# A change to a kernel

A Trainium2 kernel in raw Bass. Each change is traced through the code before it is run; then its result is given, and at the end why.

## The inputs

From the reference program:

~~~python
kernel_name = 'mk_lm_tower_d1_tok_ids1024_r4_3a3f6a'
~~~

The reference program's inputs, by name, type and shape:

~~~text
x: int32 [4, 512]
L0_tok_W: float32 [50257, 256]
L0_attn_Wq: float32 [256, 256]
L0_attn_bq: float32 [256]
L0_attn_Wk: float32 [256, 256]
L0_attn_bk: float32 [256]
L0_attn_Wv: float32 [256, 256]
L0_attn_bv: float32 [256]
L0_attn_Wo: float32 [256, 256]
L0_attn_bo: float32 [256]
L0_ffn_W_qkv: float32 [256, 768]
L0_ffn_b_qkv: float32 [768]
L0_ffn_W_gate: float32 [256, 8]
L0_ffn_b_gate: float32 [8]
L0_ffn_W_experts: float32 [8, 256, 256]
L0_ffn_b_experts: float32 [8, 256]
~~~

## The kernel

This version passes the check below. Parts that the changes do not touch are left out, as marked.

~~~python
from contextlib import ExitStack
import numpy as np
import concourse.bass as bass
from concourse import mybir
F32 = mybir.dt.float32
BF16 = mybir.dt.bfloat16
I32 = mybir.dt.int32
U32 = mybir.dt.uint32
ALU = mybir.AluOpType
ACT = mybir.ActivationFunctionType
AX = mybir.AxisListType
P = 128
B = 4
T = 512
NT = T // P
D = 256
NC = D // P
H = 16
HD = D // H
G = 4
GH = H // G
E = 8
TOP_K = 2
PARTS = 3
K_OF_Q = (3, 2, 1)
NB = sum(K_OF_Q)
SHIFT_ROW = NB * HD
KROWS = SHIFT_ROW + 2
VW = 32
UNITS = G * NT
LEAD = (7, 6)
EPS = 1e-5
NEG = -1.0e38
SCALE = float(HD) ** -0.5
TWO_ONES = float(np.array([0x3F803F80], np.uint32).view(np.float32)[0])
LOCAL, FULL = 0, 1
SMAX_TILES = (2, 4)
EXPS = (1, 2)
PAIRS = NT * E // 4
BESIDE = [0, 4, 4, 4, 4, 4, 4, 0, 0]
BIAS_PAIR = 2
FIRST_SHIFT = 2
def at(b, per_batch, k):
    return b * per_batch + k
def expert_bank(s):
    return 2 * (s // E) + s % 2, s % E // 2, (s + 2) % 4
def ahead_of(kind, b, u, more):
    head = u + LEAD[kind]
    if head < H:
        return [(kind, b, SMAX_TILES[kind] * head + i) for i in range(SMAX_TILES[kind])]
    if kind == FULL and more:
        first, end = (-(-SMAX_TILES[LOCAL] * LEAD[LOCAL] * (head - H + j) // LEAD[FULL]) for j in (0, 1))
        return [(LOCAL, b + 1, k) for k in range(first, end)]
    return []
def tower(nc, x, tok_w, wq, bq, wk, bk, wv, bv, wo, bo, wqkv, bqkv, wg, bg, wexp, bexp, out):
    with ExitStack() as ctx:
        def sb(name, shape, dt=F32):
            return ctx.enter_context(nc.sbuf_tensor(name, shape, dt))
        def sem(name):
            return ctx.enter_context(nc.semaphore(name))
        def both(name):
            return [sem(f"local_{name}"), sem(f"full_{name}")]
        ids = sb("ids", [P, B * NT], I32)
        h = sb("h", [P, B * NT, D])
        h2 = sb("h2", [P, NT, D])
        y = h2
# ... lines 67 to 82 left out
        QS = [sb(f"QS{k}", [P, H, T], BF16) for k in (0, 1)]
        KS = [sb(f"KS{k}", [P, H, T], BF16) for k in (0, 1)]
        VS = [sb(f"VS{k}", [P, NT, H, VW]) for k in (0, 1)]
        prob = sb("prob", [P, 2, GH, T])
        OT = sb("OT", [P, T])
        AO = xn[FULL]
        AOT = xT[FULL]
        AF = sb("AF", [P, NT, GH * HD])
# ... lines 91 to 114 left out
        before = sb("before", [P, E, E])
        rank = sb("rank", [P, NT, E])
        comb = sb("comb", [P, NT, E])
        SC = [ctx.enter_context(nc.psum_tensor(f"SC{i}", [P, T], F32)) for i in (0, 1)]
        ST = ctx.enter_context(nc.psum_tensor("ST", [P, 4, T], F32))
        OB = ctx.enter_context(nc.psum_tensor("OB", [P, T], F32))
        X = ctx.enter_context(nc.psum_tensor("X", [P, T], F32))
# ... lines 122 to 125 left out
        scratch = [nc.dram_tensor(f"scratch{k}", [4, HD, PARTS, 8, T], BF16).ap() for k in (0, 1)]
        s_ids = sem("ids_loaded")
        s_first = sem("first_rows_gathered")
        s_gather = sem("other_rows_gathered")
        s_w = sem("qkv_weights_loaded")
        s_w2 = sem("other_weights_loaded")
        s_const = sem("constants_set")
        s_zero = sem("zeros_set")
        s_ones = sem("ones_set")
        s_stats = both("stats")
        s_join = both("halves_joined")
# ... lines 137 to 143 left out
        s_part1 = both("part1")
        s_rest = both("rest")
        s_part2 = both("part2")
        s_part3 = both("part3")
        s_v_ps = both("v_in_psum")
        s_v = both("v")
        s_written = both("parts_written")
        s_stacked = [both("stacked_low"), both("stacked_high")]
        s_sc_ps = both("row_scores")
        s_max = both("maxima")
# ... lines 154 to 157 left out
        s_shrow = both("shift_rows")
        s_st_ps = both("transposed_scores")
        s_prob = both("probabilities")
        s_pv = both("unit_times_v")
        s_OT = both("OT")
        s_OT_ps = both("OT_turned")
        s_rden = both("reciprocals")
        s_norm = both("group_normalised")
        s_hb = sem("bo_added")
        s_ao_ps = sem("AO_turned")
        s_ao = sem("AOT")
        s_wo_ps = sem("projected")
        s_h2 = sem("h2")
        s_gate_ps = sem("gate_in_psum")
        s_gs = sem("gate_steps")
        s_gexp = sem("gate_exp")
        s_comb = sem("comb")
        s_comb_ps = sem("comb_turned")
        s_combT = sem("combT")
        s_eb_ps = sem("expert_bias_in_psum")
        s_y0 = sem("y_begun")
        s_moe_ps = sem("expert_in_psum")
        s_moe = sem("expert_added")
        s_yadd = sem("attention_added")
        s_out = sem("output_written")
        GATE_STEPS = 9
        QK_LOADS, OTHER_LOADS = 9, 12
        STACK_LOADS = 16 * 2 * PARTS
        block = ctx.enter_context(nc.Block())
        @block.sync
        def _(sp):
            sp.dma_start(ids[:, :], x).then_inc(s_ids, 16)
            for dst, src in ((w_q, wq), (w_k, wk), (w_v, wv)):
                sp.dma_start(dst[:, :, :], src.rearrange("(c p) n -> p c n", p=P)).then_inc(s_w, 16)
            for j, src in enumerate((bq, bk)):
                for c in range(NC):
                    sp.dma_start(qk_bias[LOCAL][:, j, c:c + 1], src[c * P:(c + 1) * P].unsqueeze(1)).then_inc(s_w, 16)
            for dst, src in ((v_bias[LOCAL], bv), (o_bias, bo)):
                sp.dma_start(dst[:, :], src.rearrange("(a n) -> a n", a=1).to_broadcast([P, D])).then_inc(s_w, 16)
            sp.dma_start(w_o[:, :, :], wo.rearrange("(c p) n -> p c n", p=P)).then_inc(s_w2, 16)
            sp.dma_start(w_qkv[:, :, :], wqkv.rearrange("(c p) n -> p c n", p=P)).then_inc(s_w2, 16)
# ... lines 199 to 210 left out
            def stack(kind, b, m):
# ... lines 212 to 218 left out
                for a, n in enumerate(K_OF_Q):
# ... lines 220 to 222 left out
                    for dst, src in ((QS, q[:, a:a + 1].to_broadcast([HD, n, 8 * T])), (KS, k[:, 0:n])):
                        sp.dma_start(dst[kind][rows, heads, :].rearrange("r n t -> r (n t)"), src)\
                            .then_inc(s_stacked[m][kind], 16)
            def shift_rows(kind, b, g):
                sp.wait_ge(s_shT[kind], at(b, G, g + 1))
                for j in range(2):
                    sp.dma_start(QS[kind][SHIFT_ROW + j:SHIFT_ROW + j + 1, g * GH:(g + 1) * GH, :],
                                 shiftT[kind][j * GH:(j + 1) * GH, :]).then_inc(s_shrow[kind], 16)
            out_v = out.rearrange("b (w p) d -> b p w d", p=P)
            def row(b, more):
                for g in range(1, G):
                    shift_rows(LOCAL, b, g)
                if more:
                    stack(LOCAL, b + 1, 0)
                for m in range(NC):
                    stack(FULL, b, m)
                if more:
                    stack(LOCAL, b + 1, 1)
                for g in range(G):
                    shift_rows(FULL, b, g)
                if more:
                    shift_rows(LOCAL, b + 1, 0)
                sp.wait_ge(s_yadd, at(b, G, G))
                sp.dma_start(out_v[b], y[:, :, :]).then_inc(s_out, 16)
# ... lines 247 to 256 left out
        def _(pool):
            pool.memset(minus_half[:, :], -0.5).then_inc(s_zero, 1)
            pool.memset(eps[:, :], EPS).then_inc(s_zero, 1)
            pool.memset(ident[:, :], 0.0).then_inc(s_zero, 1)
            pool.memset(ident_bf[:, :], 0.0).then_inc(s_zero, 1)
            pool.memset(mask_q[:, :], 0.0).then_inc(s_zero, 1)
            pool.memset(mask_k[:, :], 0.0).then_inc(s_zero, 1)
            pool.memset(before[:, :, :], 1.0).then_inc(s_zero, 1)
            def gather(t):
                pool.indirect_dma_start(
                    h[:, t, :], None, tok_w,
                    bass.IndirectOffsetOnAxis(ap=ids[:, t:t + 1].bitcast(U32), axis=0),
                ).then_inc(s_first if t < NT else s_gather, 16)
            pool.wait_ge(s_ids, 16)
            for t in range(NT):
                gather(t)
            pool.wait_ge(s_zero, 7)
            for m in (ident, ident_bf):
                pool.affine_select(out=m[:, :], in_=m[:, :], compare_op=ALU.not_equal, fill=1.0, base=0,
                                   pattern=[[-1, P]], channel_multiplier=1).then_inc(s_const, 1)
            pool.affine_select(out=mask_q[:, :], in_=mask_q[:, :], compare_op=ALU.is_ge, fill=NEG, base=0,
                               pattern=[[-1, P]], channel_multiplier=1).then_inc(s_const, 1)
            pool.affine_select(out=mask_k[:, :], in_=mask_k[:, :], compare_op=ALU.is_ge, fill=NEG, base=0,
                               pattern=[[1, P]], channel_multiplier=-1).then_inc(s_const, 1)
            pool.affine_select(out=before[:, :, :], in_=before[:, :, :], compare_op=ALU.is_gt, fill=0.0,
                               base=0, pattern=[[1, E], [-1, E]], channel_multiplier=0).then_inc(s_const, 1)
            def inv_std(kind, b):
                pool.wait_ge(s_mv[kind], at(b, 2, 2))
                pool.tensor_tensor(var_eps[:, :], var[kind][:, :], eps[:, :], ALU.add)\
                    .then_inc(s_eps[kind], 1)
                pool.wait_ge(s_eps[kind], at(b, 1, 1))
                pool.tensor_tensor(rstd[kind][:, :], var_eps[:, :], minus_half[:, :], ALU.pow)\
                    .then_inc(s_rstd[kind], 1)
            def third_part(kind, b, i):
                pool.wait_ge(s_part2[kind], at(b, 4, i + 1))
                pool.tensor_tensor(parts[kind][:, i, 2, :], rest[kind][:, i % 2, :], parts[kind][:, i, 1, :],
                                   ALU.subtract).then_inc(s_part3[kind], 1)
            def add_bo(b):
                pool.wait_ge(s_xn[LOCAL], at(b, NT, NT))
                for t in range(NT):
                    pool.tensor_tensor(h[:, b * NT + t, :], h[:, b * NT + t, :], o_bias[:, :], ALU.add)\
                        .then_inc(s_hb, 1)
            def row(b, more):
                if more:
                    inv_std(LOCAL, b + 1)
                    for i in (0, 1):
                        third_part(LOCAL, b + 1, i)
                inv_std(FULL, b)
                if more:
                    for i in (2, 3):
                        third_part(LOCAL, b + 1, i)
                for i in range(4):
                    third_part(FULL, b, i)
                if more:
                    add_bo(b + 1)
                for g in range(G):
                    pool.wait_ge(s_norm[FULL], at(b, G, g + 1))
                    pool.wait_ge(s_moe, at(b, NT * E, NT * E))
                    part = y[:, :, g * GH * HD:(g + 1) * GH * HD]
                    pool.tensor_tensor(part, part, AF[:, :, :], ALU.add).then_inc(s_yadd, 1)
            inv_std(LOCAL, 0)
            for i in range(4):
                third_part(LOCAL, 0, i)
            for t in range(NT, B * NT):
                gather(t)
            pool.wait_ge(s_w, 16 * QK_LOADS)
            add_bo(0)
            with pool.Fori(0, B - 1) as b:
                row(b, True)
            row(B - 1, False)
        @block.scalar
        def _(act):
            def first_part(kind, b, i):
                act.wait_ge(s_qk_ps[kind], at(b, 4, i + 1))
                act.activation(parts[kind][:, i, 0, :], qk_bank[kind][i], ACT.Identity,
                               bias=qk_bias[kind][:, i % 2, i // 2:i // 2 + 1]).then_inc(s_part1[kind], 1)
            def second_part(kind, b, i):
                act.wait_ge(s_rest[kind], at(b, 4, i + 1))
                act.copy(parts[kind][:, i, 1, :], rest[kind][:, i % 2, :]).then_inc(s_part2[kind], 1)
            def copy_AO(b, c):
                act.wait_ge(s_ao_ps, at(b, NC, c + 1))
                act.copy(AOT[:, c, :], ST[:, c, :]).then_inc(s_ao, 1)
            def copy_shift(kind, b, g):
                act.wait_ge(s_shT_ps[kind], at(b, G, g + 1))
                if g > 0:
                    act.wait_ge(s_shrow[kind], at(b, 32 * G, 32 * g))
                act.copy(shiftT[kind][:, :], X_bf[0:2 * GH, 0:T]).then_inc(s_shT[kind], 1)
            def copy_OT(kind, b, g):
                act.wait_ge(s_pv[kind], at(b, UNITS, NT * (g + 1)))
                if g > 0:
                    act.wait_ge(s_OT_ps[kind], at(b, G, g))
                elif kind == FULL:
                    act.wait_ge(s_OT_ps[LOCAL], at(b, G, G))
                act.copy(OT[:, :], OB[:, :]).then_inc(s_OT[kind], 1)
            def exps(kind, b, u):
                slot = u % 2
                if u >= 2:
                    act.wait_ge(s_pv[kind], at(b, UNITS, u - 1))
                elif kind == FULL:
                    act.wait_ge(s_pv[LOCAL], at(b, UNITS, UNITS))
                for e in range(EXPS[kind]):
                    n = EXPS[kind] * u + e
                    act.wait_ge(s_st_ps[kind], at(b, EXPS[kind] * UNITS, n + 1))
                    if kind == FULL:
                        dst, src = prob[:, slot, 2 * e:2 * e + 2, :], ST[:, 2 * e:2 * e + 2, :]
                    else:
                        w = 2 * P if u % NT < NT - 1 else P
                        dst, src = prob[:, slot, :, 0:w], ST_local[:, 4 * slot:4 * slot + 4, 0:w]
                    act.activation(dst, src, ACT.Exp, scale=SCALE).then_inc(s_prob[kind], 1)
            def slots(kind, b, more):
                for u in range(UNITS):
                    exps(kind, b, u)
                    if u % 4 == 1 + kind and u < 12:
                        copy_shift(kind, b, u // 4 + 1)
                    if u == 14 and kind == FULL and more:
                        copy_shift(LOCAL, b + 1, 0)
                    if u % 4 == 0 and u > 0:
                        copy_OT(kind, b, u // 4 - 1)
                copy_OT(kind, b, G - 1)
            def row(b, more):
                slots(LOCAL, b, more)
                copy_AO(b, 0)
                if more:
                    first_part(LOCAL, b + 1, 0)
                    first_part(LOCAL, b + 1, 1)
                copy_AO(b, 1)
                if more:
                    second_part(LOCAL, b + 1, 0)
                    second_part(LOCAL, b + 1, 1)
                    first_part(LOCAL, b + 1, 2)
                    first_part(LOCAL, b + 1, 3)
                for c in range(NC):
                    act.wait_ge(s_xT_ps[FULL], at(b, NC, c + 1))
                    act.copy(xT[FULL][:, c, :], xT_bank[FULL][c]).then_inc(s_xT[FULL], 1)
                if more:
                    second_part(LOCAL, b + 1, 2)
                    second_part(LOCAL, b + 1, 3)
                act.wait_ge(s_gs, at(b, GATE_STEPS, 3))
                act.activation(gexp[:, :, :], logit[:, :, :], ACT.Exp).then_inc(s_gexp, 1)
                for m in range(NC):
                    first_part(FULL, b, 2 * m)
                    first_part(FULL, b, 2 * m + 1)
                    second_part(FULL, b, 2 * m)
                    second_part(FULL, b, 2 * m + 1)
                act.wait_ge(s_comb_ps, at(b, 1, 1))
                act.copy(combT[:, :], X[0:E, :]).then_inc(s_combT, 1)
                copy_shift(FULL, b, 0)
                slots(FULL, b, more)
            act.wait_ge(s_w, 16 * QK_LOADS)
            for m in range(NC):
                first_part(LOCAL, 0, 2 * m)
# ... lines 408 to 416 left out
        def _(dve):
            def row_stats(kind, b, t):
                src = h[:, b * NT + t, :] if kind == LOCAL else h2[:, t, :]
                dve.bn_stats(stats[:, t, :], src).then_inc(s_stats[kind], 1)
            def mean_var(kind, b):
                dve.wait_ge(s_stats[kind], at(b, NT, NT))
                mean_e, sq_e, mean_o, sq_o = (stats[:, :, j] for j in (1, 2, 4, 5))
                dve.tensor_tensor(apart[:, :], mean_e, mean_o, ALU.subtract).then_inc(s_join[kind], 1)
                dve.tensor_tensor(mean[kind][:, :], mean_e, mean_o, ALU.add).then_inc(s_join[kind], 1)
                dve.tensor_tensor(var[kind][:, :], sq_e, sq_o, ALU.add).then_inc(s_join[kind], 1)
                dve.wait_ge(s_join[kind], at(b, 4, 3))
                dve.scalar_tensor_tensor(out=apart[:, :], in0=apart[:, :], scalar=0.25, in1=apart[:, :],
                                         op0=ALU.mult, op1=ALU.mult).then_inc(s_join[kind], 1)
                dve.tensor_scalar(mean[kind][:, :], mean[kind][:, :], 0.5, None, ALU.mult).then_inc(s_mv[kind], 1)
                dve.wait_ge(s_join[kind], at(b, 4, 4))
                dve.scalar_tensor_tensor(out=var[kind][:, :], in0=var[kind][:, :], scalar=1.0 / D, in1=apart[:, :],
                                         op0=ALU.mult, op1=ALU.add).then_inc(s_mv[kind], 1)
            def norm_apply(kind, b):
                dve.wait_ge(s_rstd[kind], at(b, 1, 1))
                for t in range(NT):
                    src = h[:, b * NT + t, :] if kind == LOCAL else h2[:, t, :]
                    dve.tensor_scalar(xn[kind][:, t, :], src, mean[kind][:, t:t + 1], rstd[kind][:, t:t + 1],
                                      ALU.subtract, ALU.mult).then_inc(s_xn[kind], 1)
            def copy_x(b):
                for c in range(NC):
                    dve.wait_ge(s_xT_ps[LOCAL], at(b, NC, c + 1))
                    dve.tensor_copy(xT[LOCAL][:, c, :], xT_bank[LOCAL][c]).then_inc(s_xT[LOCAL], 1)
            def leave_rest(kind, b, i):
                dve.wait_ge(s_part1[kind], at(b, 4, i + 1))
                if i >= 2:
                    dve.wait_ge(s_part3[kind], at(b, 4, i - 1))
                dve.scalar_tensor_tensor(out=rest[kind][:, i % 2, :], in0=qk_bank[kind][i],
                                         scalar=qk_bias[kind][:, i % 2, i // 2:i // 2 + 1],
                                         in1=parts[kind][:, i, 0, :], op0=ALU.add, op1=ALU.subtract)\
                    .then_inc(s_rest[kind], 1)
            def store_v(kind, b, j):
                dve.wait_ge(s_v_ps[kind], at(b, 2, j + 1))
                dve.tensor_tensor(VS[kind][:, 2 * j:2 * j + 2, :, 0:HD],
                                  SC[j][:, :].rearrange("p (t n d) -> p t n d", t=2, n=H),
                                  v_bias[kind][:, :].rearrange("p (o n d) -> p o n d", o=1, n=H)
                                  .to_broadcast([P, 2, H, HD]), ALU.add).then_inc(s_v[kind], 1)
            def maxima(kind, b, k):
                n = SMAX_TILES[kind]
                head, i = k // n, k % n
                dve.wait_ge(s_sc_ps[kind], at(b, n * H, k + 1))
                if kind == FULL:
                    dve.tensor_reduce(neg_max[FULL][:, i, head:head + 1], SC[k % 2][:, :], AX.X, ALU.max,
                                      negate=True).then_inc(s_max[kind], 1)
                else:
                    dve.tensor_reduce(neg_max[LOCAL][:, 2 * i:2 * i + 2, head],
                                      SC[k % 2][:, :].rearrange("p (w k) -> p w k", w=2), AX.X, ALU.max,
                                      negate=True).then_inc(s_max[kind], 1)
                if (k + 1) % (n * GH) == 0:
                    g = head // GH
                    own = neg_max[kind][:, :, g * GH:(g + 1) * GH]
                    dve.wait_ge(s_max[kind], at(b, n * H, k + 1))
                    if g > 0:
                        dve.wait_ge(s_shT_ps[kind], at(b, G, g))
                    dve.tensor_copy(shift[kind][:, :, 0:GH], own).then_inc(s_sh1[kind], 1)
                    dve.wait_ge(s_sh1[kind], at(b, G, g + 1))
                    dve.tensor_tensor(shift[kind][:, :, GH:2 * GH], own, shift[kind][:, :, 0:GH], ALU.subtract)\
                        .then_inc(s_sh[kind], 1)
            def normalise(kind, b, g):
                dve.wait_ge(s_OT_ps[kind], at(b, G, g + 1))
                o = X[:, :].rearrange("p (t i v) -> p t i v", t=NT, i=GH)
                dve.reciprocal(rden[:, :, :], o[:, :, :, HD]).then_inc(s_rden[kind], 1)
                dve.wait_ge(s_rden[kind], at(b, G, g + 1))
                if kind == FULL and g > 0:
                    dve.wait_ge(s_yadd, at(b, G, g))
                dst = AF[:, :, :] if kind == FULL else AO[:, :, g * GH * HD:(g + 1) * GH * HD]
                for t in range(NT):
                    last = dve.tensor_tensor(dst[:, t, :].rearrange("p (i d) -> p i d", i=GH), o[:, t, :, 0:HD],
                                             rden[:, t, :].unsqueeze(2).to_broadcast([P, GH, HD]), ALU.mult)
                last.then_inc(s_norm[kind], 1)
            def slots(kind, b, more):
                for u in range(UNITS):
                    if u % 4 == 2 - 2 * kind and u >= 6:
                        normalise(kind, b, u // 4 - 1 - kind)
                    for step in ahead_of(kind, b, u, more):
                        maxima(*step)
                    if kind == LOCAL and more and u == 9:
                        for t in range(NT):
                            row_stats(LOCAL, b + 1, t)
                        mean_var(LOCAL, b + 1)
                    if kind == LOCAL and more and u == 11:
                        norm_apply(LOCAL, b + 1)
                    if kind == LOCAL and more and u == 13:
                        copy_x(b + 1)
                for g in range(G - 1 - kind, G):
                    normalise(kind, b, g)
            def gate_step(b, ins, k):
                ins.then_inc(s_gs, 1)
                dve.wait_ge(s_gs, at(b, GATE_STEPS, k))
            def gate_logits(b):
                def step(ins, k):
                    gate_step(b, ins, k)
                dve.wait_ge(s_gate_ps, at(b, 1, 1))
                step(dve.tensor_tensor(logit[:, :, :], X[:, 0:NT * E].rearrange("p (t e) -> p t e", t=NT),
                                       gate_bias[:, :].unsqueeze(1).to_broadcast([P, NT, E]), ALU.add), 1)
                step(dve.tensor_reduce(neg_top[:, :], logit[:, :, :], AX.X, ALU.max, negate=True), 2)
                step(dve.tensor_tensor(logit[:, :, :], logit[:, :, :],
                                       neg_top[:, :].unsqueeze(2).to_broadcast([P, NT, E]), ALU.add), 3)
            def gate_weights(b):
                def step(ins, k):
                    gate_step(b, ins, k)
                dve.wait_ge(s_gexp, at(b, 1, 1))
                step(dve.tensor_reduce(gden[:, :], gexp[:, :, :], AX.X, ALU.add), 4)
                dve.reciprocal(grec[:, :], gden[:, :])
                by_e = gexp[:, :, :].unsqueeze(3).to_broadcast([P, NT, E, E])
                by_j = gexp[:, :, :].unsqueeze(2).to_broadcast([P, NT, E, E])
                dve.tensor_tensor(above[:, :, :, :], by_j, by_e, ALU.is_gt)
                step(dve.tensor_tensor(equal[:, :, :, :], by_j, by_e, ALU.is_equal), 5)
                step(dve.tensor_tensor(equal[:, :, :, :], equal[:, :, :, :],
                                       before[:, :, :].unsqueeze(1).to_broadcast([P, NT, E, E]), ALU.mult), 6)
                step(dve.tensor_tensor(above[:, :, :, :], above[:, :, :, :], equal[:, :, :, :], ALU.add), 7)
                step(dve.tensor_reduce(rank[:, :, :], above[:, :, :, :], AX.X, ALU.add), 8)
                step(dve.scalar_tensor_tensor(out=rank[:, :, :], in0=rank[:, :, :], scalar=TOP_K - 0.5,
                                              in1=gexp[:, :, :], op0=ALU.is_lt, op1=ALU.mult), 9)
                dve.tensor_tensor(comb[:, :, :], rank[:, :, :],
                                  grec[:, :].unsqueeze(2).to_broadcast([P, NT, E]), ALU.mult).then_inc(s_comb, 1)
            def add_biases(b, n):
                dve.wait_ge(s_moe, at(b, NT * E, n))
                for j in range(2):
                    dve.wait_ge(s_eb_ps, at(b, 2, j + 1))
                    src = (OB, X)[j][:, :].rearrange("p (t n) -> p t n", t=2)
                    dve.tensor_tensor(y[:, 2 * j:2 * j + 2, :], src, y[:, 2 * j:2 * j + 2, :], ALU.add)\
                        .then_inc(s_y0, 1)
            def add_expert(b, n):
                s = 2 * (n // 4) + n % 2
                t, j, bank = expert_bank(s)
                e = 2 * j + n % 4 // 2
                if n % 4 < 2:
                    dve.wait_ge(s_moe_ps, at(b, NT * E // 2, s + 1))
                if n == 0:
                    dve.wait_ge(s_comb, at(b, 1, 1))
                elif n == 4 * BIAS_PAIR:
                    dve.wait_ge(s_y0, at(b, 2, 2))
                elif n % (2 * E) >= 2:
                    dve.wait_ge(s_moe, at(b, NT * E, n - 1))
                dve.scalar_tensor_tensor(out=y[:, t, :], in0=ST[:, bank, (e % 2) * D:(e % 2 + 1) * D],
                                         scalar=comb[:, t, e:e + 1], in1=y[:, t, :],
                                         op0=ALU.mult, op1=ALU.add).then_inc(s_moe, 1)
            def row(b, more):
                slots(LOCAL, b, more)
                if more:
                    leave_rest(LOCAL, b + 1, 0)
                    leave_rest(LOCAL, b + 1, 1)
                dve.wait_ge(s_hb, at(b, NT, NT))
                dve.wait_ge(s_out, at(b, 16, 1))
                for j in range(2):
                    dve.wait_ge(s_wo_ps, at(b, 2, j + 1))
                    dve.tensor_tensor(h2[:, 2 * j:2 * j + 2, :],
                                      ST[:, j, :].rearrange("p (t n) -> p t n", t=2),
                                      h[:, bass.ds(b * NT + 2 * j, 2), :], ALU.add).then_inc(s_h2, 1)
                    dve.wait_ge(s_h2, at(b, 2, j + 1))
                    row_stats(FULL, b, 2 * j)
                    row_stats(FULL, b, 2 * j + 1)
                mean_var(FULL, b)
                if more:
                    store_v(LOCAL, b + 1, 0)
                norm_apply(FULL, b)
                if more:
                    leave_rest(LOCAL, b + 1, 2)
                    leave_rest(LOCAL, b + 1, 3)
                    store_v(LOCAL, b + 1, 1)
                gate_logits(b)
                for i in range(4):
                    leave_rest(FULL, b, i)
                gate_weights(b)
                for j in range(2):
                    store_v(FULL, b, j)
                k = 0
                for q in range(PAIRS + 1):
                    if q == BIAS_PAIR + 1:
                        add_biases(b, 4 * (q - 1))
                    adds = range(4 * (q - 1), 4 * q) if q > 0 else range(0)
                    for i in range(max(len(adds), BESIDE[q])):
                        if i < len(adds):
                            add_expert(b, adds[i])
                        if i < BESIDE[q]:
                            maxima(FULL, b, k)
                            k += 1
                slots(FULL, b, more)
            def set_ones(k):
                dve.memset(KS[k][SHIFT_ROW:KROWS, :, :].bitcast(F32), TWO_ONES).then_inc(s_ones, 1)
                dve.memset(VS[k][:, :, :, HD + 1:VW], 0.0).then_inc(s_ones, 1)
                dve.memset(VS[k][:, :, :, HD:HD + 1], 1.0).then_inc(s_ones, 1)
            dve.memset(apart[:, :], 0.0).then_inc(s_out, 1)
            set_ones(LOCAL)
            dve.wait_ge(s_first, 16 * NT)
            for t in range(NT):
                row_stats(LOCAL, 0, t)
            mean_var(LOCAL, 0)
            norm_apply(LOCAL, 0)
            copy_x(0)
            dve.wait_ge(s_w, 16 * QK_LOADS)
            for i in range(4):
                leave_rest(LOCAL, 0, i)
            for j in range(2):
                store_v(LOCAL, 0, j)
            set_ones(FULL)
            for k in range(LEAD[LOCAL] * SMAX_TILES[LOCAL]):
                maxima(LOCAL, 0, k)
            dve.wait_ge(s_gather, 16 * NT * (B - 1))
            dve.wait_ge(s_w2, 16 * OTHER_LOADS)
            with dve.Fori(0, B - 1) as b:
                row(b, True)
            row(B - 1, False)
        @block.tensor
        def _(pe):
            def turn_x(kind, b):
                for t in range(NT):
                    pe.wait_ge(s_xn[kind], at(b, NT, t + 1))
                    for c in range(NC):
                        mm = pe.transpose(xT_bank[kind][c][:, t * P:(t + 1) * P], xn[kind][:, t, c * P:(c + 1) * P],
                                          ident[:, :])
                        if t == NT - 1:
                            mm.then_inc(s_xT_ps[kind], 1)
            def project_qk(kind, b, i):
                pe.wait_ge(s_xT[kind], at(b, NC, NC))
                j, m = i % 2, i // 2
                for c in range(NC):
                    w = (w_q, w_k)[j][:, c, m * P:(m + 1) * P] if kind == LOCAL else \
                        w_qkv[:, c, j * D + m * P:j * D + (m + 1) * P]
                    mm = pe.matmul(qk_bank[kind][i], w, xT[kind][:, c, :], start=(c == 0), stop=(c == NC - 1))
                mm.then_inc(s_qk_ps[kind], 1)
            def project_v(kind, b, j):
                if kind == LOCAL:
                    pe.wait_ge(s_rest[LOCAL], at(b, 4, j + 1))
                for t in (2 * j, 2 * j + 1):
                    for c in range(NC):
                        w = w_v[:, c, :] if kind == LOCAL else w_qkv[:, c, 2 * D:3 * D]
                        mm = pe.matmul(SC[j][:, (t % 2) * D:(t % 2 + 1) * D], xT[kind][:, c, t * P:(t + 1) * P], w,
                                       start=(c == 0), stop=(c == NC - 1))
                mm.then_inc(s_v_ps[kind], 1)
            def row_scores(kind, b, k):
                n = SMAX_TILES[kind]
                head, i = k // n, k % n
                if k >= 2:
                    pe.wait_ge(s_max[kind], at(b, n * H, k - 1))
                elif kind == FULL:
                    pe.wait_ge(s_v[FULL], at(b, 2, 2))
                elif isinstance(b, int) and b == 0:
                    pe.wait_ge(s_v[LOCAL], 2)
                else:
                    pe.wait_ge(s_max[FULL], at(b - 1, 4 * H, 4 * H))
                if head % 8 == 0 and i == 0:
                    pe.wait_ge(s_stacked[head // 8][kind], at(b, STACK_LOADS, STACK_LOADS))
                bank = SC[k % 2]
                if kind == FULL:
                    pe.matmul(bank[:, :], QS[FULL][0:SHIFT_ROW, head, i * P:(i + 1) * P], KS[FULL][0:SHIFT_ROW, head, :],
                              start=True, stop=True).then_inc(s_sc_ps[FULL], 1)
                    return
                for w in (2 * i, 2 * i + 1):
                    q = QS[LOCAL][0:SHIFT_ROW, head, w * P:(w + 1) * P]
                    o = (w % 2) * 2 * P
                    if w > 0:
                        pe.matmul(bank[:, o:o + 2 * P], q, KS[LOCAL][0:SHIFT_ROW, head, (w - 1) * P:(w + 1) * P],
                                  start=(w % 2 == 0), stop=False, skip_group_check=True)
                    else:
                        for j in range(2):
                            pe.matmul(bank[:, j * P:(j + 1) * P], q, KS[LOCAL][0:SHIFT_ROW, head, 0:P],
                                      start=(j == 0), stop=False, skip_group_check=True)
                        pe.matmul(bank[:, 0:P], ident_bf[:, :], mask_q[:, :], start=False, stop=False,
                                  skip_group_check=True)
                    mm = pe.matmul(bank[:, o + P:o + 2 * P], ident_bf[:, :], mask_q[:, :], start=False,
                                   stop=(w % 2 == 1), skip_group_check=True)
                mm.then_inc(s_sc_ps[LOCAL], 1)
            def turn_shift(kind, b, g):
                pe.wait_ge(s_sh[kind], at(b, G, g + 1))
                for t in range(NT):
                    mm = pe.transpose(X_bf[0:2 * GH, t * P:(t + 1) * P], shift[kind][:, t, :], ident_bf[:, :])
                mm.then_inc(s_shT_ps[kind], 1)
            def scores(kind, b, u, e):
                g, kt = u // NT, u % NT
                if kt == 0 and e == 0:
                    pe.wait_ge(s_shrow[kind], at(b, 32 * G, 32 * (g + 1)))
                keys = slice(kt * P, (kt + 1) * P)
                if kind == FULL:
                    if u > 0:
                        pe.wait_ge(s_prob[FULL], at(b, 2 * UNITS, 2 * (u - 1) + e + 1))
                    else:
                        pe.wait_ge(s_moe, at(b, NT * E, NT * E))
                    for i in (2 * e, 2 * e + 1):
                        head = g * GH + i
                        mm = pe.matmul(ST[:, i, :], KS[FULL][0:KROWS, head, keys], QS[FULL][0:KROWS, head, :],
                                       start=True, stop=True)
                    mm.then_inc(s_st_ps[FULL], 1)
                    return
                if u >= 2:
                    pe.wait_ge(s_prob[LOCAL], at(b, UNITS, u - 1))
                w = 2 * P if kt < NT - 1 else P
                for i in range(GH):
                    head = g * GH + i
                    bank = ST_local[:, 4 * (u % 2) + i, :]
                    pe.matmul(bank[:, 0:w], KS[LOCAL][0:KROWS, head, keys], QS[LOCAL][0:KROWS, head, kt * P:kt * P + w],
                              start=(i % 2 == 0), stop=False, skip_group_check=True)
                    mm = pe.matmul(bank[:, 0:P], ident_bf[:, :], mask_k[:, :], start=False, stop=(i % 2 == 1),
                                   skip_group_check=True)
                mm.then_inc(s_st_ps[LOCAL], 1)
            def times_v(kind, b, u, half=0):
                g, kt = u // NT, u % NT
                pe.wait_ge(s_prob[kind], at(b, EXPS[kind] * UNITS, EXPS[kind] * (u + 1)))
                if u == 0:
                    pe.wait_ge(s_v[kind], at(b, 2, 2))
                if kt == 0:
                    if g > 0:
                        pe.wait_ge(s_OT[kind], at(b, G, g))
                    elif kind == FULL:
                        pe.wait_ge(s_y0, at(b, 2, 1))
                w = 2 * P if kt < NT - 1 else P
                columns = slice(half * 2 * P, (half + 1) * 2 * P) if kind == FULL else slice(kt * P, kt * P + w)
                source = columns if kind == FULL else slice(0, w)
                for i in range(GH):
                    mm = pe.matmul(OB[VW * i:VW * (i + 1), columns], VS[kind][:, kt, g * GH + i, :],
                                   prob[:, u % 2, i, source], start=(kt == 0 and half == 0),
                                   stop=(kt == NT - 1), skip_group_check=True)
                if kind == LOCAL or half == 1:
                    mm.then_inc(s_pv[kind], 1)
            def turn_O(kind, b, g):
                pe.wait_ge(s_OT[kind], at(b, G, g + 1))
                for t in range(NT):
                    mm = pe.transpose(X[:, t * P:(t + 1) * P], OT[:, t * P:(t + 1) * P], ident[:, :])
                mm.then_inc(s_OT_ps[kind], 1)
            def slots(kind, b, more):
                for u in range(UNITS):
                    ahead = ahead_of(kind, b, u, more)
                    quarters = [ahead[i * len(ahead) // 4:(i + 1) * len(ahead) // 4] for i in range(4)]
                    if kind == FULL:
                        scores(kind, b, u, 0)
# ... lines 747 to 749 left out
                        for step in quarters[1]:
                            row_scores(*step)
                    else:
                        if u > 0:
                            scores(kind, b, u, 0)
                        for step in quarters[0] + quarters[1]:
                            row_scores(*step)
                    if u % 4 == 1 + kind and u < 12:
                        pe.wait_ge(s_shT[kind], at(b, G, u // 4 + 1))
                        if u // 4 == 2:
                            pe.wait_ge(s_norm[kind], at(b, G, 1))
                        turn_shift(kind, b, u // 4 + 1)
                    if u == 14 and kind == FULL and more:
                        pe.wait_ge(s_norm[FULL], at(b, G, 2))
                        turn_shift(LOCAL, b + 1, 0)
                    if u == 15 and kind == FULL:
                        turn_O_in(kind, b, u, more)
                    if u > 0:
                        times_v(kind, b, u - 1)
                    for step in quarters[2]:
                        row_scores(*step)
                    if u > 0 and kind == FULL:
                        times_v(kind, b, u - 1, 1)
                    for step in quarters[3]:
                        row_scores(*step)
                    if u % 4 == 1 + 2 * kind and u >= 5 and u < 15:
                        turn_O_in(kind, b, u, more)
                    if kind == LOCAL and more and u == 12:
                        turn_x(LOCAL, b + 1)
                    if kind == LOCAL and more and u == 14:
                        project_qk(LOCAL, b + 1, 0)
                for half in range(1 + kind):
                    times_v(kind, b, UNITS - 1, half)
            def turn_O_in(kind, b, u, more):
                if u < 12:
                    pe.wait_ge(s_shT[kind], at(b, G, u // 4 + 2))
                elif kind == FULL and more:
                    pe.wait_ge(s_shT[LOCAL], at(b + 1, G, 1))
                else:
                    pe.wait_ge(s_norm[kind], at(b, G, 2))
                turn_O(kind, b, u // 4 - 1)
            def last_group(kind, b):
                pe.wait_ge(s_norm[kind], at(b, G, G - 1))
                turn_O(kind, b, G - 1)
            def turn_AO(b, c):
                pe.wait_ge(s_norm[LOCAL], at(b, G, 2 * (c + 1)))
                for t in range(NT):
                    mm = pe.transpose(ST[:, c, t * P:(t + 1) * P], AO[:, t, c * P:(c + 1) * P], ident[:, :])
                mm.then_inc(s_ao_ps, 1)
            def two_experts(b, s, c):
                t, j, bank = expert_bank(s)
                if c == 0 and s < 4:
                    pe.wait_ge(s_rest[FULL], at(b, 4, s + 1))
                elif c == 0:
                    pe.wait_ge(s_moe, at(b, NT * E, 4 * (s // 2 - 2) + 3 + s % 2))
                mm = pe.matmul(ST[:, bank, :], xT[FULL][:, c, t * P:(t + 1) * P], w_exp[:, c, 2 * j:2 * j + 2, :],
                               start=(c == 0), stop=(c == NC - 1))
                if c == NC - 1:
                    mm.then_inc(s_moe_ps, 1)
            def row(b, more):
                slots(LOCAL, b, more)
                turn_AO(b, 0)
                last_group(LOCAL, b)
                if more:
                    project_qk(LOCAL, b + 1, 1)
                turn_AO(b, 1)
                if more:
                    project_qk(LOCAL, b + 1, 2)
                pe.wait_ge(s_ao, at(b, NC, NC))
                for j in range(2):
                    for t in (2 * j, 2 * j + 1):
                        for c in range(NC):
                            mm = pe.matmul(ST[:, j, (t % 2) * D:(t % 2 + 1) * D], AOT[:, c, t * P:(t + 1) * P],
                                           w_o[:, c, :], start=(c == 0), stop=(c == NC - 1))
# ... lines 824 to 833 left out
                        mm = pe.matmul(X[:, t * E:(t + 1) * E], xT[FULL][:, c, t * P:(t + 1) * P], w_gate[:, c, :],
                                       start=(c == 0), stop=(c == NC - 1))
                mm.then_inc(s_gate_ps, 1)
                if more:
                    pe.wait_ge(s_rest[LOCAL], at(b + 1, 4, 4))
                for i in range(4):
                    project_qk(FULL, b, i)
                if more:
                    pe.wait_ge(s_v[LOCAL], at(b + 1, 2, 2))
                for j in range(2):
                    project_v(FULL, b, j)
                k = 0
                for q in range(PAIRS + 1):
                    for i in range(4):
                        if q < PAIRS:
                            two_experts(b, 2 * q + i // 2, i % 2)
                        for _ in range(BESIDE[q] * i // 4, BESIDE[q] * (i + 1) // 4):
                            row_scores(FULL, b, k)
                            k += 1
                            if k == GH * SMAX_TILES[FULL] + FIRST_SHIFT:
                                pe.wait_ge(s_y0, at(b, 2, 2))
                                turn_shift(FULL, b, 0)
                    if q == BIAS_PAIR - 1:
                        pe.wait_ge(s_comb, at(b, 1, 1))
                        for t in range(NT):
                            mm = pe.transpose(X[0:E, t * P:(t + 1) * P], comb[:, t, :], ident[:, :])
                        mm.then_inc(s_comb_ps, 1)
                    if q == BIAS_PAIR:
                        pe.wait_ge(s_combT, at(b, 1, 1))
                        for j in range(2):
                            for t in (2 * j, 2 * j + 1):
                                mm = pe.matmul((OB, X)[j][:, (t % 2) * D:(t % 2 + 1) * D],
                                               combT[:, t * P:(t + 1) * P], exp_bias[:, :], start=True, stop=True)
                            mm.then_inc(s_eb_ps, 1)
                slots(FULL, b, more)
                if more:
                    scores(LOCAL, b + 1, 0, 0)
                last_group(FULL, b)
            pe.wait_ge(s_const, 5)
            pe.wait_ge(s_w, 16 * QK_LOADS)
            turn_x(LOCAL, 0)
            for i in range(4):
# ... lines 876 to 878 left out
            for k in range(LEAD[LOCAL] * SMAX_TILES[LOCAL]):
                row_scores(LOCAL, 0, k)
                if k + 1 == GH * SMAX_TILES[LOCAL] + FIRST_SHIFT:
                    turn_shift(LOCAL, 0, 0)
            pe.wait_ge(s_rest[LOCAL], 4)
            pe.wait_ge(s_ones, 6)
            pe.wait_ge(s_w2, 16 * OTHER_LOADS)
# ... lines 886 to 889 left out
_INS = ['x', 'L0_tok_W', 'L0_attn_Wq', 'L0_attn_bq', 'L0_attn_Wk', 'L0_attn_bk', 'L0_attn_Wv', 'L0_attn_bv',
        'L0_attn_Wo', 'L0_attn_bo', 'L0_ffn_W_qkv', 'L0_ffn_b_qkv', 'L0_ffn_W_gate', 'L0_ffn_b_gate',
        'L0_ffn_W_experts', 'L0_ffn_b_experts']
def kernel(**inputs):
# ... lines 894 to 897 left out
    for name in _INS:
# ... lines 899 to 903 left out
        args.append(nc.dram_tensor(f"in_{name}", a.shape, mybir.dt.from_np(a.dtype), kind="ExternalInput").ap())
    out = nc.dram_tensor("out", (B, T, D), F32, kind="ExternalOutput").ap()
    tower(nc, *args, out)
    result = run_bass_kernel_spmd(nc, [arrays], core_ids=[0])
    return result.results[0]["out"]
~~~

## The check

Each version is built for the chip and then run in the instruction-level simulator with its race detector on. The run must end, and the outputs must be finite and agree with the reference within bounds. A version can fail by a data race, a semaphore race, a deadlock, NaN or inf, wrong values, a read of memory that it has not written, or a refusal by the build. The simulator fills memory that was never written with NaN and refuses most reads of bytes that still belong to an earlier tile.

## Change 1, to the kernel above

~~~diff
--- before.py
+++ after.py
@@ -43,7 +43,7 @@
 def at(b, per_batch, k):
     return b * per_batch + k
 def expert_bank(s):
-    return 2 * (s // E) + s % 2, s % E // 2, (s + 2) % 4
+    return 2 * (s // E) + s % 2, s % E // 2, s % 4
 def ahead_of(kind, b, u, more):
     head = u + LEAD[kind]
     if head < H:
@@ -175,7 +175,7 @@
         s_comb_ps = sem("comb_turned")
         s_combT = sem("combT")
         s_eb_ps = sem("expert_bias_in_psum")
-        s_y0 = sem("y_begun")
+        s_yb = sem("biases_added")
         s_moe_ps = sem("expert_in_psum")
         s_moe = sem("expert_added")
         s_yadd = sem("attention_added")
@@ -317,10 +317,11 @@
             inv_std(LOCAL, 0)
             for i in range(4):
                 third_part(LOCAL, 0, i)
+            pool.wait_ge(s_w, 16 * QK_LOADS)
+            add_bo(0)
+            pool.wait_ge(s_stacked[1][LOCAL], STACK_LOADS)
             for t in range(NT, B * NT):
                 gather(t)
-            pool.wait_ge(s_w, 16 * QK_LOADS)
-            add_bo(0)
             with pool.Fori(0, B - 1) as b:
                 row(b, True)
             row(B - 1, False)
@@ -495,6 +496,7 @@
                     for step in ahead_of(kind, b, u, more):
                         maxima(*step)
                     if kind == LOCAL and more and u == 9:
+                        dve.wait_ge(s_gather, 16 * NT * (B - 1))
                         for t in range(NT):
                             row_stats(LOCAL, b + 1, t)
                         mean_var(LOCAL, b + 1)
@@ -540,19 +542,21 @@
                     dve.wait_ge(s_eb_ps, at(b, 2, j + 1))
                     src = (OB, X)[j][:, :].rearrange("p (t n) -> p t n", t=2)
                     dve.tensor_tensor(y[:, 2 * j:2 * j + 2, :], src, y[:, 2 * j:2 * j + 2, :], ALU.add)\
-                        .then_inc(s_y0, 1)
+                        .then_inc(s_yb, 1)
             def add_expert(b, n):
-                s = 2 * (n // 4) + n % 2
+                last_pair = n >= 4 * (PAIRS - 1)
+                turn, half = (n % 4 // 2, n % 2) if last_pair else (n % 2, n % 4 // 2)
+                s = 2 * (n // 4) + turn
                 t, j, bank = expert_bank(s)
-                e = 2 * j + n % 4 // 2
-                if n % 4 < 2:
+                e = 2 * j + half
+                if half == 0:
                     dve.wait_ge(s_moe_ps, at(b, NT * E // 2, s + 1))
                 if n == 0:
                     dve.wait_ge(s_comb, at(b, 1, 1))
                 elif n == 4 * BIAS_PAIR:
-                    dve.wait_ge(s_y0, at(b, 2, 2))
+                    dve.wait_ge(s_yb, at(b, 2, 2))
                 elif n % (2 * E) >= 2:
-                    dve.wait_ge(s_moe, at(b, NT * E, n - 1))
+                    dve.wait_ge(s_moe, at(b, NT * E, n if last_pair and half == 1 else n - 1))
                 dve.scalar_tensor_tensor(out=y[:, t, :], in0=ST[:, bank, (e % 2) * D:(e % 2 + 1) * D],
                                          scalar=comb[:, t, e:e + 1], in1=y[:, t, :],
                                          op0=ALU.mult, op1=ALU.add).then_inc(s_moe, 1)
@@ -603,8 +607,8 @@
                 dve.memset(VS[k][:, :, :, HD:HD + 1], 1.0).then_inc(s_ones, 1)
             dve.memset(apart[:, :], 0.0).then_inc(s_out, 1)
             set_ones(LOCAL)
-            dve.wait_ge(s_first, 16 * NT)
             for t in range(NT):
+                dve.wait_ge(s_first, 16 * (t + 1))
                 row_stats(LOCAL, 0, t)
             mean_var(LOCAL, 0)
             norm_apply(LOCAL, 0)
@@ -617,7 +621,6 @@
             set_ones(FULL)
             for k in range(LEAD[LOCAL] * SMAX_TILES[LOCAL]):
                 maxima(LOCAL, 0, k)
-            dve.wait_ge(s_gather, 16 * NT * (B - 1))
             dve.wait_ge(s_w2, 16 * OTHER_LOADS)
             with dve.Fori(0, B - 1) as b:
                 row(b, True)
@@ -696,7 +699,7 @@
                     if u > 0:
                         pe.wait_ge(s_prob[FULL], at(b, 2 * UNITS, 2 * (u - 1) + e + 1))
                     else:
-                        pe.wait_ge(s_moe, at(b, NT * E, NT * E))
+                        pe.wait_ge(s_moe, at(b, NT * E, NT * E - 4 + 4 * e))
                     for i in (2 * e, 2 * e + 1):
                         head = g * GH + i
                         mm = pe.matmul(ST[:, i, :], KS[FULL][0:KROWS, head, keys], QS[FULL][0:KROWS, head, :],
@@ -723,7 +726,7 @@
                     if g > 0:
                         pe.wait_ge(s_OT[kind], at(b, G, g))
                     elif kind == FULL:
-                        pe.wait_ge(s_y0, at(b, 2, 1))
+                        pe.wait_ge(s_yb, at(b, 2, 1))
                 w = 2 * P if kt < NT - 1 else P
                 columns = slice(half * 2 * P, (half + 1) * 2 * P) if kind == FULL else slice(kt * P, kt * P + w)
                 source = columns if kind == FULL else slice(0, w)
@@ -798,9 +801,9 @@
                 mm.then_inc(s_ao_ps, 1)
             def two_experts(b, s, c):
                 t, j, bank = expert_bank(s)
-                if c == 0 and s < 4:
-                    pe.wait_ge(s_rest[FULL], at(b, 4, s + 1))
-                elif c == 0:
+                if c == 0 and s == 0:
+                    pe.wait_ge(s_rest[FULL], at(b, 4, 4))
+                elif c == 0 and s >= 4:
                     pe.wait_ge(s_moe, at(b, NT * E, 4 * (s // 2 - 2) + 3 + s % 2))
                 mm = pe.matmul(ST[:, bank, :], xT[FULL][:, c, t * P:(t + 1) * P], w_exp[:, c, 2 * j:2 * j + 2, :],
                                start=(c == 0), stop=(c == NC - 1))
@@ -851,7 +854,7 @@
                             row_scores(FULL, b, k)
                             k += 1
                             if k == GH * SMAX_TILES[FULL] + FIRST_SHIFT:
-                                pe.wait_ge(s_y0, at(b, 2, 2))
+                                pe.wait_ge(s_yb, at(b, 2, 2))
                                 turn_shift(FULL, b, 0)
                     if q == BIAS_PAIR - 1:
                         pe.wait_ge(s_comb, at(b, 1, 1))
~~~

### Trace

1. The diff, hunk by hunk.
 - `expert_bank`: the ST bank becomes `s % 4`.
 - `s_y0` is renamed `s_yb`: declaration, increment in `add_biases`, waits in `add_expert`, `times_v` and `row`.
 - Pool start: `add_bo(0)` moves before the twelve later gathers, which now also follow a wait on `s_stacked[1][LOCAL]`.
 - DVE LOCAL slot u == 9 gains the `s_gather` wait; the one before the Fori goes.
 - `add_expert`: new order and y wait in the last pair.
 - DVE start: one wait `s_first >= 64` becomes four, 16, 32, 48, 64.
 - `scores` FULL, u = 0: the `s_moe` wait becomes 28 for e = 0 and 32 for e = 1.
 - `two_experts`: s = 0 waits for all four `s_rest[FULL]`; s = 1 to 3 do not wait.

2. Expert banks at the start. Could an expert overwrite a query/key projection in ST still being read? `leave_rest` reads `qk_bank[kind][i]` after `s_part1`, so ACT's read precedes it, and `s_rest` counts the DVE read. With count 4 at s = 0, all four banks have been read by both engines, whatever the unprinted bank table says. s = 1, 2, 3 follow on the same PE queue. `leave_rest(FULL, 0..3)` waits on parts 1 and 3, never on an expert, so no cycle forms. Covered.

3. Expert bank reuse. s = 4 uses bank 0, last used by s = 0, whose adds are n = 0 and 2. The wait is 4*(2-2)+3+0 = 3, which covers add 2. s = 5 waits 4, covering n = 1 and 3. s = 14 uses bank 2 after s = 10 (n = 20, 22) and waits 23. s = 15 waits 24, covering n = 23. The new order starts only at n = 28, and no expert reuses a bank after s = 15.

4. The last pair. PAIRS = 8, so it is n = 28 to 31. n = 28: turn 0, half 0, s = 14, t = 2, bank 2. n = 29: s = 14, half 1. n = 30 and 31: s = 15, t = 3, bank 3. The `s_moe_ps` waits are 15 and 16, at n = 28 and 30. For y: n = 28 needs add 26 and waits 27; n = 29 needs add 28 and waits 29; n = 30 needs add 27 and waits 29; n = 31 needs add 30 and waits 31. Each (t, e) pair is still added once, with e = 6 and 7 for both. These counts agree.

5. Scores into ST. Is 28 enough for e = 0? Adds 0 to 27 include s = 12 and 13, in banks 0 and 1. Scores e = 0 write `ST[:, 0]` and `ST[:, 1]`, while DVE may still read banks 2 and 3. The Trainium skill says collisions are per bank and quadrant, so different banks are safe. e = 1 waits 32 before banks 2 and 3. ACT's exp e = 0 reads banks 0 and 1 only. With the old mapping 12 and 13 lay in banks 2 and 3; the new mapping matches the new wait. OB is still protected in `times_v` by `s_yb`, and pool's sum into y still waits for all 32 adds.

6. The rename. `add_biases` increments `s_yb` twice per row; waits 2b+2 at n = 8, 2b+1 in `times_v` and 2b+2 before `turn_shift` match. No printed use of `s_y0` remains.

7. Late gathers. Could `s_stacked[1][LOCAL] >= 96` hang? The row-0 third parts are issued by pool before the wait, and `add_bo(0)` needs only `s_xn[LOCAL]` and the weights. The initial stack calls on sync are partly left out; nothing printed makes them need the later rows. Row 1 increments need `third_part(LOCAL, 1, ...)`, which pool issues after this wait, so only row 0 can meet 96. Who reads h rows 4 to 15 first? `row_stats(LOCAL, 1, t)` at u = 9, now behind `s_gather >= 192`, the total of twelve gathers. `norm_apply` follows on DVE, and pool's `add_bo(1)` follows through `s_xn`. The row-0 residual add reads only rows 0 to 3. This move holds.

8. The first gathers. Pool issues `for t in range(NT): gather(t)` with no wait between, each `.then_inc(s_first, 16)`. All four are in flight together on one semaphore. DVE now does `dve.wait_ge(s_first, 16 * (t + 1))` and then `bn_stats` of `h[:, t, :]`. Is count 16 proof that gather 0 has landed? The Trainium skill's DMA page says SWDGE posts +1 from each of 16 engines, which finish independently, and that with two DMAs in flight on one semaphore a partial wait can pass on the later DMA's increments. For example 15 engines of gather 0 plus one of gather 1 give 16, while part of `h[:, 0, :]` is unwritten. The same holds at 32 and 48. Only 64 is a total that cannot be met otherwise.

9. Is there another edge that orders the gathers? The same queue is not one: that page says two DMAs through the same engine are not ordered in completion. Pool's later wait on `s_zero` concerns memsets. Other DMA waits printed take totals too: `s_w` 144, `s_w2` 192, `s_gather` 192, `s_stacked` 96 per half and row. `s_shrow` takes steps of 32, yet its next pair is gated: `shift_rows` g needs `s_shT`, whose copy waited for the earlier 32*g. `s_first` has no such gate. The suspicion stands.

10. Weighing. The bank change, the add order, the score waits and the gather move all close. The remaining fault is at the very start: waits 16, 32 and 48 on `s_first` can be met by increments of different gathers. A detector following that completion rule should name the semaphore first, ahead of the underlying unordered read of h. The doubt is whether the detector treats one pool queue's DMAs as finishing in order; then nothing else found would stop the run. The forecast is a semaphore race.

Verdict before the run: it fails with a semaphore race (chance of passing: 31 in 100).

### Result

The version failed with a semaphore race.

~~~text
SemaphoreRace: DVE (I-1137) waits for semaphore $101 first_rows_gathered >= 16, which can be met by Pool (I-338) (incremented it to 16) and also by Pool (I-347) (incremented it to 64): on hardware the wait may pass after either.
~~~

## Trying a fix

Step 8 found it: the wait for 16 is `16 * (t + 1)` at t = 0, and Pool I-338 and I-347, raising `first_rows_gathered` to 16 and 64, are `gather` calls in flight together. Each row tile needs its own semaphore, which also cures 32 and 48 and keeps the early start.

~~~diff
--- before.py
+++ after.py
@@ -126,5 +126,5 @@
         scratch = [nc.dram_tensor(f"scratch{k}", [4, HD, PARTS, 8, T], BF16).ap() for k in (0, 1)]
         s_ids = sem("ids_loaded")
-        s_first = sem("first_rows_gathered")
+        s_first = [sem(f"first_rows_gathered{t}") for t in range(NT)]
         s_gather = sem("other_rows_gathered")
         s_w = sem("qkv_weights_loaded")
@@ -267,5 +267,5 @@
                     h[:, t, :], None, tok_w,
                     bass.IndirectOffsetOnAxis(ap=ids[:, t:t + 1].bitcast(U32), axis=0),
-                ).then_inc(s_first if t < NT else s_gather, 16)
+                ).then_inc(s_first[t] if t < NT else s_gather, 16)
             pool.wait_ge(s_ids, 16)
             for t in range(NT):
@@ -609,5 +609,5 @@
             set_ones(LOCAL)
             for t in range(NT):
-                dve.wait_ge(s_first, 16 * (t + 1))
+                dve.wait_ge(s_first[t], 16)
                 row_stats(LOCAL, 0, t)
             mean_var(LOCAL, 0)
~~~

Each of the four semaphores receives one gather's 16 and nothing else, so a wait for 16 proves that its rows landed before `bn_stats` reads them. Three more semaphores should fit in the 256. A left-out use of `s_first` would break, though none is likely. The run stopped early, so a fault in the late gathers or in the expert banks could still show; the counts recounted there agree. Chance of passing: 84 in 100.

The patched version passed the check.

The pass confirms that one semaphore per first-row gather removes the race and that three more semaphores fit; it was not run on a chip. The patch cures the fault: `row_stats(LOCAL, 0, t)` still starts once its own rows have landed, and only three semaphores are given up. That no left-out line uses `s_first` was a guess, which the clean build and run bear out.

## Why change 1 failed

The rule comes from the message and from the Trainium skill's DMA page: the 16 engines of a DMA finish independently, and with two DMAs in flight on one semaphore a partial count can be filled by the later one. By that page a chip would be harmed too: `bn_stats` could read part of `h[:, 0, :]` before it lands. Before the change, the single `dve.wait_ge(s_first, 16 * NT)` ahead of the loop protected all four reads.

The trace in hindsight. Steps 8 and 9 decided it, and both hold. The result settles step 10's doubt for this wait: the detector does not take the increments of these gathers on `s_first` as landing in order, although they share one Pool queue. The pass of the patched version, which still has the other edits, agrees with the closings of steps 2 to 7 as far as the simulator goes. Step 7 rested partly on left-out lines of `stack` and of the initial sync calls, and step 2 set aside an unprinted bank table.

To carry over. When one wait for the total of several DMAs on a shared semaphore is split into per-DMA thresholds, check that each DMA is issued only after the earlier ones completed; otherwise keep the wait for the total or give each DMA its own semaphore, since while several are in flight on a shared one no partial count of it proves that a given one of them has landed.
